# A change to a kernel

A Trainium2 kernel in raw Bass. Each change is traced through the code before it is run; then its result is given, and at the end why.

## The inputs

From the reference program:

~~~python
kernel_name = 'mk_audio_tower_d1_tok_audfeat256_r4_ce6d4f'
~~~

The reference program's inputs, by name, type and shape:

~~~text
x: float32 [8, 750, 64]
L0_tok_W_qry: float32 [64, 64]
L0_tok_W_key: float32 [64, 64]
L0_tok_v: float32 [64]
L0_tok_b: float32 [64]
L0_attn_q_weight: float32 [64, 64]
L0_ffn_gate_w: float32 [64, 16]
L0_ffn_gate_b: float32 [16]
L0_ffn_w1: float32 [16, 64, 128]
L0_ffn_w2: float32 [16, 64, 128]
L0_ffn_w3: float32 [16, 128, 64]
~~~

## The kernel

This version passes the check below. Parts that the changes do not touch are left out, as marked.

~~~python
from contextlib import ExitStack
import concourse.bass as bass
from concourse import mybir
F32 = mybir.dt.float32
F32R = mybir.dt.float32r
ALU = mybir.AluOpType
ACT = mybir.ActivationFunctionType
AX = mybir.AxisListType
NB, L, C = 8, 750, 64
WIN = 9
NW = L - WIN + 1
TW, NT = 108, 7
TL = NW - (NT - 1) * TW
KW = TW + WIN - 1
NPAIR = NB // 2
NWP = NT * TW
HALF = NW // 2
NQ = 372
BK = 4 * TW
SEG = 84
QW = 764
KXW = SEG * WIN
E, HID = 16, 128
TOK = NB * NW
CH, NCH = 496, 12
TOKP = CH * NCH
C_HALF = 4
YT = CH // 4
GB = NB // 2
NPE = E // 2
BIG = 3.0e38
AHEAD, DMA_AHEAD = 1, 16
def tile_n(t):
    return TW if t < NT - 1 else TL
def build(nc, x, wq_tok, wk_tok, v_tok, b_tok, q_weight, gate_w, gate_b, w1, w2, w3, out):
    ctx = ExitStack()
    place = [16512]
    def at(name, shape, dt=F32, offset=None):
        size = 4
        for n in shape[1:]:
            size *= n
        if offset is None:
            offset = place[0]
            place[0] += (size + 31) // 32 * 32
        return nc.alloc_sbuf_tensor_at(name, list(shape), dt, offset=offset)
# ... lines 46 to 60 left out
    w_f = [at(f"w{k}_f", [128, E * HID]) for k in (1, 2)]
    w_hi = [at(f"w{k}_hi", [128, E, HID], F32R) for k in (1, 2)]
    w_lo = [at(f"w{k}_lo", [128, E, HID], F32R) for k in (1, 2)]
# ... lines 64 to 68 left out
    x_t = at("x_t", [128, 2, L])
# ... lines 70 to 91 left out
    o_t = at("o_t", [C, NWP])
    assert place[0] <= t_base
    bn_c = at("bn_c", [TW, NT, C])
    assert place[0] <= a_end
    place[0] = t_base
    x3 = at("x3", [128, TOKP], F32R)
# ... lines 98 to 109 left out
    d_t = at("d_t", [NT * E, NB, TW])
    assert place[0] <= t_end
    place[0] = a_base
    sil = [at(f"sil{k}", [HID, CH]) for k in range(2)]
# ... lines 114 to 118 left out
    h2_c = at("h2_c", [YT, 4, C])
    fin = at("fin", [YT, 4, C])
    assert place[0] <= tail_base
    h2_d = nc.dram_tensor("h2_d", [TOKP, C], F32).ap()
    dt_d = nc.dram_tensor("dt_d", [E, TOKP], F32).ap()
    ps = ctx.enter_context(nc.psum_tensor("ps", [128, 8, 512], F32))
    def sem(name):
        return ctx.enter_context(nc.semaphore(name))
    tok_loaded, w_loaded, pool_const, dve_const, act_const = (
        sem(n) for n in ("tok_loaded", "w_loaded", "pool_const", "dve_const", "act_const"))
    sums_read = sem("sums_read")
    w_split = sem("w_split")
    x_loaded = [sem(f"x_loaded{p}") for p in range(NPAIR)]
    xt_ps, xt_sb, q_ps, q_sb, k_ps, k_sb = (sem(n) for n in ("xt_ps", "xt_sb", "q_ps", "q_sb", "k_ps", "k_sb"))
    sum_done, tanh_done, sc_ps, sc_sb, sct_ps, wt_copied = (
        sem(n) for n in ("sum_done", "tanh_done", "sc_ps", "sc_sb", "sct_ps", "wt_copied"))
    shifted, exp_done, wt_ready, band_ready, bt_ps = (
        sem(n) for n in ("shifted", "exp_done", "wt_ready", "band_ready", "bt_ps"))
    bt_sb, h_ps, h_sb = (sem(n) for n in ("bt_sb", "h_ps", "h_sb"))
    mean_ready, sq_ready, var_ready, rstd_ready, xn_ready = (
        sem(n) for n in ("mean_ready", "sq_ready", "var_ready", "rstd_ready", "xn_ready"))
    xs_loaded, kt_ps, khi_sb, klo_sb, qq_ps, qhi_sb, qlo_sb = (
        sem(n) for n in ("xs_loaded", "kt_ps", "khi_sb", "klo_sb", "qq_ps", "qhi_sb", "qlo_sb"))
    s_ps, sig_done, av_done, o_sb, ot_ps, h2_ready, h2_stored = (
        sem(n) for n in ("s_ps", "sig_done", "av_done", "o_sb", "ot_ps", "h2_ready", "h2_stored"))
    mean2, sq2, var2, rstd2, xn2_ready, x2t_ps, x2hi_sb, x2_ready, x3_stored = (
        sem(n) for n in ("mean2", "sq2", "var2", "rstd2", "xn2_ready", "x2t_ps", "x2hi_sb", "x2_ready", "x3_stored"))
    gate_ps, gate_sb, b_init, routed, rw_ready, disp_ready, dt_ps, dt_sb, dt_stored = (
        sem(n) for n in ("gate_ps", "gate_sb", "b_init", "routed", "rw_ready", "disp_ready", "dt_ps", "dt_sb",
                         "dt_stored"))
    pad_stored = sem("pad_stored")
    h_ready, sil_done, prod_done, out_done, scale_done, add_done, y_done, fin_done = (
        sem(n) for n in ("h_ready", "sil_done", "prod_done", "out_done", "scale_done", "add_done", "y_done",
                         "fin_done"))
    db_loaded = [sem(f"db_loaded{k}") for k in range(4)]
    h2_loaded, out_stored = sem("h2_loaded"), sem("out_stored")
    dve_step, pool_step = sem("dve_step"), sem("pool_step")
    out_rows = out.rearrange("b n c -> (b n) c")
    N_TOK_LOADS, N_W_LOADS = 2 * 2 + 2, 2 * 5 + 2
    block = ctx.enter_context(nc.Block())
    @block.sync
    def _(sp):
# ... lines 161 to 167 left out
        def load(dst, src):
            sp.dma_start(dst, src).then_inc(w_loaded, 16)
        for half in halves:
            load(qw_f[half, 0:C], q_weight)
            load(qw_f[half, C:128], q_weight)
            load(gw_f[half, :], gate_w)
            for w, dst in ((w1, w_f[0]), (w2, w_f[1])):
                load(dst[half, :].rearrange("d (e h) -> d e h", h=HID), w.rearrange("e d h -> d e h"))
        load(gb_row[:], gate_b.rearrange("(a e) -> a e", a=1).broadcast_to([TW, E]))
        load(w3_s[:], w3.rearrange("e h o -> h e o"))
        def stage_in(b, par):
            sp.wait_ge(xs_loaded, b * 32)
            for k in range(2):
                sp.dma_start(xs[par][:, :, k, :], xn_all[:, bass.ds(b, 1), :, :].rearrange("p a t c -> p (a t) c")
                             ).then_inc(xs_loaded, 16)
        def store_h2(b):
            sp.wait_ge(h2_ready, b + 1)
            rows = h2_d[bass.ds(b * NW, (NT - 1) * TW), :].rearrange("(t p) c -> p t c", p=TW)
            sp.dma_start(rows, h2_s[:, 0:NT - 1, :]).then_inc(h2_stored, 16)
            sp.dma_start(h2_d[bass.ds(b * NW + (NT - 1) * TW, TL), :], h2_s[0:TL, NT - 1, :]).then_inc(h2_stored, 16)
        def store_x3(b):
            sp.wait_ge(x2_ready, b + 1)
            sp.dma_start(x3[:, bass.ds(b * NW, NW)].bitcast(F32), x2_s[:, 0:NW].bitcast(F32)).then_inc(x3_stored, 16)
        def step(b, par, more, tail, lag):
            if lag:
                store_x3(b - 2)
            if tail:
                store_h2(b - 1)
            if more:
                sp.wait_ge(av_done, (b + 1) * NT)
                stage_in(b + 2, par)
        sp.wait_ge(sums_read, 1)
        sp.wait_ge(xn_ready, 1)
        sp.wait_ge(xt_sb, NPAIR)
        sp.wait_ge(k_ps, NPAIR)
        stage_in(0, 0)
        stage_in(1, 1)
        sp.wait_ge(xn_ready, NPAIR)
        sp.wait_ge(b_init, 1)
        sp.dma_start(h2_d[TOK:TOKP, :], zrow[0:TOKP - TOK, :]).then_inc(pad_stored, 16)
        sp.dma_start(dt_d[:, TOK:TOKP], zrow[:, 0:TOKP - TOK]).then_inc(pad_stored, 16)
        step(0, 0, True, False, False)
        step(1, 1, True, True, False)
        with sp.Fori(0, 2) as i:
            step(i * 2 + 2, 0, True, True, True)
            step(i * 2 + 3, 1, True, True, True)
        step(6, 0, False, True, True)
        step(7, 1, False, True, True)
        def store_dt(g):
            sp.wait_ge(dt_sb, g + 1)
            for b in range(g * GB, (g + 1) * GB):
                rows = bass.AP(dt_d.tensor, dt_d.offset + b * NW, [[TW, NT - 1], [TOKP, E], [1, TW]])
                sp.dma_start(rows, d_t[0:(NT - 1) * E, b, :]).then_inc(dt_stored, 16)
                sp.dma_start(dt_d[:, b * NW + (NT - 1) * TW:(b + 1) * NW],
                             d_t[(NT - 1) * E:NT * E, b, 0:TL]).then_inc(dt_stored, 16)
        def load_db(c, p):
            src = dt_d[2 * p:2 * p + 2, bass.ds(c * CH, CH)].unsqueeze(1).broadcast_to([2, C, CH])
            sp.dma_start(db[p % 4][:], src).then_inc(db_loaded[p % 4], 16)
        def load_h2(c):
            rows = h2_d[bass.ds(c * CH, CH), :].rearrange("(j p) c -> p j c", p=YT)
            sp.dma_start(h2_c[:, :, :], rows).then_inc(h2_loaded, 16)
        def chunk(c, late=False):
            for p in range(NPE):
                sp.wait_ge(scale_done, c * NPE + p - 3)
                load_db(c, p)
                if late and p == 4:
                    store_dt(1)
                if p == 6:
                    sp.wait_ge(fin_done, c + AHEAD)
                    sp.dma_start(out_rows[bass.ds((c - 1) * CH, CH), :].rearrange("(j p) c -> p j c", p=YT),
                                 fin[:, :, :]).then_inc(out_stored, 16)
                    load_h2(c)
# ... lines 240 to 270 left out
    def _(pool):
# ... lines 272 to 292 left out
        nc.gpsimd.affine_select(out=band[:], in_=band[:], compare_op=ALU.is_ge, fill=0.0, base=WIN - 1,
                                pattern=[[-1, 13 * WIN]], channel_multiplier=1).then_inc(pool_const, 1)
        def norm_a(p):
            h = h_all[:, bass.ds(p * 2, 2), :, :].rearrange("q b t c -> q (b t) c")
            pool.wait_ge(mean_ready, p + 1)
            nc.gpsimd.tensor_tensor(ln_c[:], h, ln_s[:, 0, :].unsqueeze(2).broadcast_to([TW, 2 * NT, C]),
                                    ALU.subtract).then_inc(pool_step, 1)
            pool.wait_ge(pool_step, p + 1)
            nc.gpsimd.tensor_tensor(ln_sq[:], ln_c[:], ln_c[:], ALU.mult).then_inc(sq_ready, 1)
        def bands(p):
            pool.wait_ge(wt_ready, p + 1)
            if p:
                pool.wait_ge(bt_ps, p * 4)
            m = band[:].rearrange("q (u r) -> q u r", r=WIN).unsqueeze(1).broadcast_to([TW, NT, 13, WIN])
            for b in range(2):
                f = wt[:, b, :, :].unsqueeze(2).broadcast_to([TW, NT, 13, WIN])
                nc.gpsimd.tensor_tensor(band_a[:, b * NT:(b + 1) * NT, :].rearrange("q n (u r) -> q n u r", r=WIN),
                                        f, m, ALU.mult).then_inc(band_ready, 1)
        def rstd_a(p):
            pool.wait_ge(var_ready, p + 1)
            nc.gpsimd.tensor_tensor(ln_s[:, 3, :], ln_s[:, 2, :], neg_half[:], ALU.pow).then_inc(rstd_ready, 1)
        for p in range(NPAIR):
            bands(p)
            if p > 1:
                rstd_a(p - 2)
            if p > 0:
                norm_a(p - 1)
        rstd_a(NPAIR - 2)
        norm_a(NPAIR - 1)
        rstd_a(NPAIR - 1)
        def centre(b):
            pool.wait_ge(mean2, b + 1)
            nc.gpsimd.tensor_tensor(bn_c[:], h2_s[:], bn_s[:, 0, :].unsqueeze(2).broadcast_to([TW, NT, C]),
                                    ALU.subtract).then_inc(pool_step, 1)
            pool.wait_ge(pool_step, b + NPAIR + 1)
            nc.gpsimd.tensor_tensor(bn_sq[:], bn_c[:], bn_c[:], ALU.mult).then_inc(sq2, 1)
        def normed(b):
            pool.wait_ge(var2, b + 1)
            nc.gpsimd.tensor_tensor(bn_s[:, 3, :], bn_s[:, 2, :], neg_half[:, 0:NT], ALU.pow).then_inc(rstd2, 1)
            pool.wait_ge(rstd2, b + 1)
            pool.wait_ge(x2t_ps, b + AHEAD)
            nc.gpsimd.tensor_tensor(xn2[:], bn_c[:].unsqueeze(2).broadcast_to([TW, NT, 2, C]),
                                    bn_s[:, 3, :].unsqueeze(2).unsqueeze(3).broadcast_to([TW, NT, 2, C]),
                                    ALU.mult).then_inc(xn2_ready, 1)
# ... lines 337 to 339 left out
        def chunk(c, first):
            for p in range(1, NPE):
                pool.wait_ge(scale_done, c * NPE + p + 1)
                pool.wait_ge(add_done, c * 7 + p - 1)
                if p < NPE - 1:
                    nc.gpsimd.tensor_tensor(acc[:], acc[:], res[p % 2][:], ALU.add).then_inc(add_done, 1)
                else:
                    if not first:
                        pool.wait_ge(y_done, c)
                    nc.gpsimd.tensor_tensor(acc_f[:], acc[:], res[p % 2][:], ALU.add).then_inc(add_done, 1)
# ... lines 350 to 357 left out
    def _(act):
        def twice(v):
            return v.rearrange("(a p b) -> a p b", a=1, b=1).broadcast_to([2, C, 1])
        halves = (slice(0, C), slice(C, 128))
        act.dma_start(b_col[:], twice(b_tok)).then_inc(tok_loaded, 16)
        act.dma_start(v_col[:], twice(v_tok)).then_inc(tok_loaded, 16)
        act.wait_ge(pool_const, 2)
        for half in halves:
            act.dma_start(wq_bd[half, half], wq_tok).then_inc(tok_loaded, 16)
            act.dma_start(wk_bd[half, half], wk_tok).then_inc(tok_loaded, 16)
        def tokens_out(p):
            act.wait_ge(xt_ps, p + 1)
            if p >= 2:
                act.wait_ge(k_ps, p - 1)
            bank = 6 * (p % 2)
            act.copy(x_t[:, p % 2, 0:BK], ps[:, bank, 0:BK])
            act.copy(x_t[:, p % 2, BK:L], ps[:, bank + 1, 0:L - BK]).then_inc(xt_sb, 1)
        def projected(p):
            act.wait_ge(q_ps, p + 1)
            if p == 0:
                act.wait_ge(tok_loaded, N_TOK_LOADS * 16)
            nc.scalar.activation(qb[:, p, 8:8 + NW].rearrange("q (h n) -> q h n", h=2), ps[:, 2:4, 0:HALF],
                                 ACT.Identity, bias=b_col[:]).then_inc(q_sb, 1)
            act.wait_ge(k_ps, p + 1)
            act.copy(kx[:, p, 0:L].rearrange("q (h n) -> q h n", h=2), ps[:, 4:6, 0:L // 2]).then_inc(k_sb, 1)
        def exps(p):
            act.wait_ge(shifted, p + 1)
            nc.scalar.activation(wt[:], wt[:], ACT.Exp).then_inc(exp_done, 1)
        def tanhs(p, i):
            act.wait_ge(sum_done, p * 3 + i + 1)
            v = th[:, p % 2, :].rearrange("q (r n) -> q r n", n=QW)[:, 3 * i:3 * i + 3, 8:8 + NW]
            nc.scalar.activation(v, v, ACT.Tanh).then_inc(tanh_done, 1)
        def scores_out(p):
            act.wait_ge(sc_ps, p + 1)
            if p:
                act.wait_ge(sct_ps, p)
            act.copy(sc_s[:, 0:NW].rearrange("q (h n) -> q h n", h=2), ps[0:96, 0:2, 0:HALF]).then_inc(sc_sb, 1)
        def bands_out(p):
            for b in range(2):
                for k in range(2):
                    n = 4 - k
                    act.wait_ge(bt_ps, p * 4 + 2 * b + k + 1)
                    last = act.copy(band_t[:, 7 * b + 4 * k:7 * b + 4 * k + n, :].rearrange("q t n -> q (t n)"),
                                    ps[0:KW, 4 + 2 * b + k, 0:n * TW])
            last.then_inc(bt_sb, 1)
        def sums_out(p):
            act.wait_ge(h_ps, p + 1)
            act.copy(h_all[:, 2 * p:2 * p + 2, :, :].rearrange("q b t c -> q b (t c)"),
                     ps[0:TW, 4:6, 0:NT * C]).then_inc(h_sb, 1)
        tokens_out(0)
        tokens_out(1)
        projected(0)
        tokens_out(2)
        projected(1)
        tanhs(0, 0)
        tokens_out(3)
        projected(2)
        tanhs(0, 1)
        projected(3)
        tanhs(0, 2)
        for p in range(NPAIR):
            more = p + 1 < NPAIR
            if p > 0:
                exps(p - 1)
            if more:
                tanhs(p + 1, 0)
            if p > 1:
                sums_out(p - 2)
            if more:
                tanhs(p + 1, 1)
            scores_out(p)
            if p > 0:
                bands_out(p - 1)
            if more:
                tanhs(p + 1, 2)
            if p == 1:
                act.wait_ge(w_loaded, N_W_LOADS * 16)
                act.copy(qw_r[:], qw_f[:]).then_inc(act_const, 1)
                act.copy(gw_r[:, 0, :], gw_f[:]).then_inc(act_const, 1)
                for k in range(2):
                    act.copy(w_hi[k][:].rearrange("d e h -> d (e h)"), w_f[k][:]).then_inc(act_const, 1)
        exps(NPAIR - 1)
        sums_out(NPAIR - 2)
        def key_hi(b, par, bank=4):
            act.wait_ge(kt_ps, b + 1)
            act.copy(k_hi[par][:, 0:BK], ps[:, bank, 0:BK])
            act.copy(k_hi[par][:, BK:NW], ps[:, bank + 1, 0:NW - BK]).then_inc(khi_sb, 1)
        def query_hi(b, par, bank=4):
            act.wait_ge(qq_ps, b + 1)
            act.copy(q_s[par][:].rearrange("q (h n) -> q h n", h=2), ps[:, bank:bank + 2, 0:NQ]).then_inc(qhi_sb, 1)
        def sigmoid(b, par, j, tail):
            n = (par + j) % 2
            act.wait_ge(s_ps, b * NT + j + 1)
            if j >= 2 or tail:
                act.wait_ge(av_done, b * NT + j - 1)
            nc.scalar.activation(att[n][0:tile_n(j)], ps[0:tile_n(j), 2 * n:2 * n + 2, 0:NQ],
                                 ACT.Sigmoid).then_inc(sig_done, 1)
        def x2_hi(b, bank=4):
            act.wait_ge(x2t_ps, b + 1 + AHEAD)
            act.wait_ge(x3_stored, b * 16 + DMA_AHEAD)
            act.wait_ge(gate_ps, b + AHEAD)
            act.copy(x2_s[:, 0:BK], ps[:, bank, 0:BK])
            act.copy(x2_s[:, BK:NW], ps[:, bank + 1, 0:NW - BK]).then_inc(x2hi_sb, 1)
        def dispatch_weights(g):
            act.wait_ge(routed, g + 1)
            nc.scalar.activation(r_w[:, 0, :], r_m[:, 2, :], ACT.Sigmoid, scale=-1.0)
            nc.scalar.activation(r_w[:, 1, :], r_m[:, 2, :], ACT.Sigmoid).then_inc(rw_ready, 1)
        def dispatch_out(g, bank):
            act.wait_ge(dt_ps, g + 1)
            act.copy(d_t[:, g * GB:(g + 1) * GB, :].rearrange("q b n -> q (b n)"), ps[0:NT * E, bank, 0:BK]
                     ).then_inc(dt_sb, 1)
        def step(b, par, prep, tail, lag):
            sigmoid(b, par, 0, tail)
            sigmoid(b, par, 1, tail)
            if lag:
                x2_hi(b - 2)
            sigmoid(b, par, 2, tail)
            sigmoid(b, par, 3, tail)
            if prep:
                key_hi(b + 1, 1 - par)
            else:
                dispatch_weights(0)
            sigmoid(b, par, 4, tail)
            sigmoid(b, par, 5, tail)
            if prep:
                query_hi(b + 1, 1 - par)
            sigmoid(b, par, 6, tail)
            if not prep:
                dispatch_out(0, 4)
        act.wait_ge(sums_read, 1)
# ... lines 488 to 490 left out
        sums_out(NPAIR - 1)
        step(0, 0, True, False, False)
        step(1, 1, True, True, False)
        with act.Fori(0, 2) as i:
            step(i * 2 + 2, 0, True, True, True)
            step(i * 2 + 3, 1, True, True, True)
        step(6, 0, True, True, True)
        step(7, 1, False, True, True)
        def silu(c, e, first):
            act.wait_ge(h_ready, c * E + e + 1)
            if not (first and e < 2):
                act.wait_ge(prod_done, c * E + e - 1)
            nc.scalar.activation(sil[e % 2][:], ps[:, e % 2, 0:CH], ACT.Silu).then_inc(sil_done, 1)
# ... lines 504 to 515 left out
                silu(c, e, False)
                if e == 3:
                    dispatch_out(1, 7)
        with act.Fori(3, NCH) as c:
            for e in range(E):
                silu(c, e, False)
    @block.tensor
    def _(pe):
        pe.wait_ge(pool_const, 11)
        def tokens_t(p):
            pe.wait_ge(x_loaded[p], 64)
            if p >= 2:
                pe.wait_ge(xt_sb, p - 1)
            for t in range(NT):
                n = TW if t < NT - 1 else L - t * TW
                bank, o = divmod(t, 4)
                last = nc.tensor.transpose(ps[:, 6 * (p % 2) + bank, o * TW:o * TW + n],
                                           xk[0:n, p, t, :, :].rearrange("q b c -> q (b c)"), ident[0:n, 0:n])
            last.then_inc(xt_ps, 1)
        def project_in(p):
            if p == 0:
                pe.wait_ge(tok_loaded, N_TOK_LOADS * 16)
            pe.wait_ge(xt_sb, p + 1)
            if p >= 1:
                pe.wait_ge(q_sb, p)
            for h in range(2):
                last = nc.tensor.matmul(ps[:, 2 + h, 0:HALF], wq_bd[:],
                                        x_t[:, p % 2, 4 + h * HALF:4 + (h + 1) * HALF], start=True, stop=True)
            last.then_inc(q_ps, 1)
            if p >= 1:
                pe.wait_ge(k_sb, p)
            for h in range(2):
                last = nc.tensor.matmul(ps[:, 4 + h, 0:L // 2], wk_bd[:],
                                        x_t[:, p % 2, h * (L // 2):(h + 1) * (L // 2)], start=True, stop=True)
            last.then_inc(k_ps, 1)
        tokens_t(0)
        for p in range(NPAIR):
            if p + 1 < NPAIR:
                tokens_t(p + 1)
            project_in(p)
        pe.wait_ge(q_sb, NPAIR)
        pe.wait_ge(k_sb, NPAIR)
        def token_scores(p, i):
            pe.wait_ge(tanh_done, p * 3 + i + 1)
            if i == 0 and p:
                pe.wait_ge(sc_sb, p)
            src = th[:, p % 2, :].rearrange("q (r n) -> q r n", n=QW)
            for h in range(2):
                for g in range(3):
                    last = nc.tensor.matmul(
                        ps[32 * g:32 * g + 32, h, 0:HALF], v_sel[:, i, :],
                        src[:, 3 * i + g, 8 + h * HALF:8 + (h + 1) * HALF], start=(i == 0), stop=(i == 2))
            if i == 2:
                last.then_inc(sc_ps, 1)
        def scores_t(p):
            pe.wait_ge(sc_sb, p + 1)
            if p:
                pe.wait_ge(wt_copied, p)
            for t in range(NT):
                bank, o = divmod(t, 4)
                last = nc.tensor.transpose(ps[0:TW, 2 + bank, o * 96:o * 96 + 96], sc_s[:, t * TW:(t + 1) * TW],
                                           ident[0:96, 0:96])
            last.then_inc(sct_ps, 1)
        def bands_t(p):
            if p:
                pe.wait_ge(h_sb, p)
            for b in range(2):
                pe.wait_ge(band_ready, 2 * p + b + 1)
                for k in range(2):
                    for t in range(4 * k, min(4 * k + 4, NT)):
                        o = t % 4
                        last = nc.tensor.transpose(ps[0:KW, 4 + 2 * b + k, o * TW:(o + 1) * TW],
                                                   band_a[:, b * NT + t, 0:KW], ident[0:TW, 0:TW])
                    last.then_inc(bt_ps, 1)
        def window_sums(p):
            pe.wait_ge(bt_sb, p + 1)
            for b in range(2):
                for t in range(NT):
                    k = tile_n(t) + WIN - 1
                    last = nc.tensor.matmul(ps[0:TW, 4 + b, t * C:(t + 1) * C], band_t[0:k, b * NT + t, :],
                                            xk[0:k, p, t, b, :], start=True, stop=True)
            last.then_inc(h_ps, 1)
        pe.wait_ge(dve_const, 3)
        for p in range(NPAIR):
            token_scores(p, 0)
            if p > 0:
                scores_t(p - 1)
            token_scores(p, 1)
            if p > 1:
                window_sums(p - 2)
            token_scores(p, 2)
            if p > 0:
                bands_t(p - 1)
        scores_t(NPAIR - 1)
        window_sums(NPAIR - 2)
        def key_t(b, par, lag=False, first=4):
            if lag:
                pe.wait_ge(x2_ready, b - 2)
            pe.wait_ge(xs_loaded, (b + 1) * 32)
            for t in range(NT):
                n = tile_n(t)
                bank, o = divmod(t, 4)
                last = nc.tensor.transpose(ps[:, first + bank, o * TW:o * TW + n],
                                           xs[par][0:n, t, :, :].rearrange("q k c -> q (k c)"), ident[0:n, 0:n])
            last.then_inc(kt_ps, 1)
        def query(b, par, first=4):
            pe.wait_ge(klo_sb, b + 1)
            for h in range(2):
                cols = slice(h * NQ, (h + 1) * NQ)
                nc.tensor.matmul(ps[:, first + h, 0:NQ], qw_r[:], k_hi[par][:, cols], start=True, stop=False)
                last = nc.tensor.matmul(ps[:, first + h, 0:NQ], qw_r[:], k_lo[par][:, cols], start=False, stop=True)
            last.then_inc(qq_ps, 1)
        def scores(b, par, j):
            n = (par + j) % 2
            m = tile_n(j)
            if j == 0:
                pe.wait_ge(qlo_sb, b + 1)
            for h in range(2):
                cols = slice(h * NQ, (h + 1) * NQ)
                for part in (k_hi, k_lo):
                    last = nc.tensor.matmul(ps[0:m, 2 * n + h, 0:NQ], part[par][:, j * TW:j * TW + m],
                                            q_s[par][:, cols], start=part is k_hi, stop=part is k_lo)
            last.then_inc(s_ps, 1)
        def values(b, par, j):
            n = (par + j) % 2
            m = tile_n(j)
            pe.wait_ge(sig_done, b * NT + j + 1)
            if j == 0:
                pe.wait_ge(o_sb, b)
            for h in range(2):
                last = nc.tensor.matmul(ps[h * C:(h + 1) * C, 6, 0:NQ], xs[par][0:m, j, 0, :], att[n][0:m, h, :],
                                        start=(j == 0), stop=(j == NT - 1))
            last.then_inc(av_done, 1)
        def back_waits(b, lag):
            if lag:
                pe.wait_ge(gate_sb, b - 1 + AHEAD)
            pe.wait_ge(o_sb, b + 1)
        def back(b):
            for t in range(NT):
                last = nc.tensor.transpose(ps[0:TW, 7, t * C:(t + 1) * C], o_t[:, t * TW:(t + 1) * TW],
                                           ident[0:C, 0:C])
            last.then_inc(ot_ps, 1)
        def norm_t(b, first=4):
            pe.wait_ge(xn2_ready, b + 1)
            if first == 6:
                pe.wait_ge(o_sb, NB)
                pe.wait_ge(gate_sb, b + AHEAD)
            for t in range(NT):
                n = tile_n(t)
                bank, o = divmod(t, 4)
                last = nc.tensor.transpose(ps[:, first + bank, o * TW:o * TW + n],
                                           xn2[0:n, t, :, :].rearrange("q k c -> q (k c)"), ident[0:n, 0:n])
            last.then_inc(x2t_ps, 1)
        def gates(b, lag=False):
            if lag:
                pe.wait_ge(h2_ready, b + 2)
            pe.wait_ge(x2_ready, b + 1)
            for t in range(NT):
                last = nc.tensor.matmul(ps[0:TW, 7, t * 2 * E:(t + 1) * 2 * E], x2_s[:, t * TW:(t + 1) * TW],
                                        gw_r[:].rearrange("d k e -> d (k e)"), start=True, stop=True)
            last.then_inc(gate_ps, 1)
        def dispatch_t(g, bank):
            pe.wait_ge(disp_ready, g + 1)
            for b in range(GB):
                last = nc.tensor.transpose(ps[0:NT * E, bank, b * TW:(b + 1) * TW],
                                           logit[:, g * GB + b, :, :].rearrange("q t e -> q (t e)"),
                                           ident[0:TW, 0:TW])
            last.then_inc(dt_ps, 1)
        def step(b, par, prep, tail, lag):
            scores(b, par, 0)
            scores(b, par, 1)
            if lag:
                norm_t(b - 2)
            values(b, par, 0)
            if tail:
                back_waits(b - 1, lag)
            scores(b, par, 2)
            if tail:
                back(b - 1)
            values(b, par, 1)
            scores(b, par, 3)
            if prep:
                key_t(b + 1, 1 - par, lag)
            values(b, par, 2)
            scores(b, par, 4)
            values(b, par, 3)
            scores(b, par, 5)
            if prep:
                query(b + 1, 1 - par)
            values(b, par, 4)
            scores(b, par, 6)
            if lag:
                gates(b - 2, True)
            values(b, par, 5)
            if not prep:
                pe.wait_ge(x2_ready, NB - 2)
                dispatch_t(0, 4)
            values(b, par, 6)
        key_t(0, 0, first=0)
        bands_t(NPAIR - 1)
        pe.wait_ge(act_const, 4)
        pe.wait_ge(dve_const, 4)
        query(0, 0, 0)
        window_sums(NPAIR - 1)
        pe.wait_ge(h_sb, NPAIR)
        step(0, 0, True, False, False)
        step(1, 1, True, True, False)
# ... lines 723 to 726 left out
        step(7, 1, False, True, True)
        pe.wait_ge(w_split, 1)
        def expert(c, e, first):
            k = e % 2
            if not (first and e < 2):
                pe.wait_ge(prod_done, c * E + e - 1)
            xc = x3[:, bass.ds(c * CH, CH)]
            for j in range(2):
                nc.tensor.matmul(ps[:, 2 * j + k, 0:CH], w_hi[j][:, e, :], xc, start=True, stop=False)
                last = nc.tensor.matmul(ps[:, 2 * j + k, 0:CH], w_lo[j][:, e, :], xc, start=False, stop=True)
            last.then_inc(h_ready, 1)
        def project(c, p, first):
            pe.wait_ge(prod_done, c * E + 2 * p + 2)
            if not (first and p < 2):
                pe.wait_ge(scale_done, c * NPE + p - 1)
            for k in range(2):
                e = 2 * p + k
                last = nc.tensor.matmul(ps[k * C:(k + 1) * C, 4 + p % 2, 0:CH], w3_s[:, e, :], prod[e % 4][:],
                                        start=True, stop=True)
            last.then_inc(out_done, 1)
        def collect(c):
            pe.wait_ge(add_done, c * 7 + 7)
            pe.wait_ge(fin_done, c + AHEAD)
            for j in range(4):
                last = nc.tensor.matmul(ps[0:YT, 6, j * C:(j + 1) * C], acc_f[:, j * YT:(j + 1) * YT], stack2[:],
                                        start=True, stop=True)
            last.then_inc(y_done, 1)
        def chunk(c, first=False, late=0):
            for p in range(NPE):
# ... lines 756 to 771 left out
                if p > 0:
                    project(c, p - 1, first)
                elif not first:
                    project(c - 1, NPE - 1, False)
                if p == 2 and not first:
                    collect(c - 1)
        chunk(0, first=True)
# ... lines 779 to 791 left out
    def _(dve):
        steps = [0]
        class Chain:
            def __init__(self, base):
                self.base, self.n = base, 0
            def link(self, ins):
                self.n += 1
                ins.then_inc(dve_step, 1)
                dve.wait_ge(dve_step, self.base + self.n)
        tt, ts = nc.vector.tensor_tensor, nc.vector.tensor_scalar
        nc.vector.memset(qb[:, :, 0:8], 0.0)
        nc.vector.memset(qb[:, :, 8 + NW:QW], 0.0)
        nc.vector.memset(kx[:, :, L:KXW], 0.0)
        nc.vector.memset(sc_s[:, NW:NWP], 0.0)
        nc.vector.memset(v_sel[:], 0.0).then_inc(dve_const, 1)
        for e in range(E):
            last = nc.vector.memset(rank[:, e:e + 1], float(E - e))
        last.then_inc(dve_const, 1)
        dve.wait_ge(dve_const, 2)
        dve.wait_ge(tok_loaded, N_TOK_LOADS * 16)
        for k in range(2):
            for i in range(3):
                last = nc.vector.tensor_copy(v_sel[k * C:(k + 1) * C, i, 3 * k + i:3 * k + i + 1],
                                             v_col[k * C:(k + 1) * C, :])
        last.then_inc(dve_const, 1)
        def sums(p, i):
            if i == 0:
                dve.wait_ge(q_sb, p + 1)
                dve.wait_ge(k_sb, p + 1)
            for g in range(3):
                r, o = 3 * g + i, (3 * i + g) * QW
                dst = th[:, p % 2, o + r:o + r + KXW].rearrange("q (s w) -> q s w", w=WIN)
                q = qb[:, p, r:r + KXW].rearrange("q (s w) -> q s w", w=WIN)
                k = kx[:, p, :].rearrange("q (s w) -> q s w", w=WIN)[:, :, r:r + 1]
                last = tt(dst, q, k.broadcast_to([128, SEG, WIN]), ALU.add)
            last.then_inc(sum_done, 1)
        def softmax_top(p):
            dve.wait_ge(sct_ps, p + 1)
            if p:
                dve.wait_ge(band_ready, 2 * p)
            for b in range(2):
                for k in range(2):
                    n = 4 - k
                    src = ps[0:TW, 2 + k, 0:n * 96].rearrange("q (t g i) -> q t g i", t=n, g=3)
                    last = nc.vector.tensor_copy(
                        wt[:, b, 4 * k:4 * k + n, :].rearrange("q t (g i) -> q t g i", g=3),
                        src[:, :, :, 3 * b:3 * b + 3])
            last.then_inc(wt_copied, 1)
            dve.wait_ge(wt_copied, p + 1)
            chain.link(nc.vector.tensor_reduce(wt_max[:], wt_rows, AX.X, ALU.max))
            tt(wt_rows, wt_rows, wt_max[:].unsqueeze(2).broadcast_to([TW, 2 * NT, WIN]), ALU.subtract
               ).then_inc(shifted, 1)
        def softmax_end(p):
            dve.wait_ge(exp_done, p + 1)
            chain.link(nc.vector.tensor_reduce(wt_sum[:], wt_rows, AX.X, ALU.add))
            chain.link(nc.vector.reciprocal(wt_sum[:], wt_sum[:]))
            tt(wt_rows, wt_rows, wt_sum[:].unsqueeze(2).broadcast_to([TW, 2 * NT, WIN]), ALU.mult
               ).then_inc(wt_ready, 1)
        def mean_a(p):
            dve.wait_ge(h_sb, p + 1)
            h = h_all[:, 2 * p:2 * p + 2, :, :].rearrange("q b t c -> q (b t) c")
            chain.link(nc.vector.tensor_reduce(ln_s[:, 1, :], h, AX.X, ALU.add))
            ts(ln_s[:, 0, :], ln_s[:, 1, :], 1.0 / C, None, ALU.mult).then_inc(mean_ready, 1)
        def var_a(p):
            dve.wait_ge(sq_ready, p + 1)
            chain.link(nc.vector.tensor_reduce(ln_s[:, 1, :], ln_sq[:], AX.X, ALU.add))
            ts(ln_s[:, 2, :], ln_s[:, 1, :], 1.0 / C, 1e-5, ALU.mult, ALU.add).then_inc(var_ready, 1)
        def normed_a(p):
            dve.wait_ge(rstd_ready, p + 1)
            tt(xn_all[:, 2 * p:2 * p + 2, :, :].rearrange("q b t c -> q (b t) c"), ln_c[:],
               ln_s[:, 3, :].unsqueeze(2).broadcast_to([TW, 2 * NT, C]), ALU.mult).then_inc(xn_ready, 1)
        wt_rows = wt[:].rearrange("q b t r -> q (b t) r")
        chain = Chain(0)
        for i in range(3):
            sums(0, i)
        for p in range(NPAIR):
            more = p + 1 < NPAIR
            if p > 0:
                softmax_top(p - 1)
                softmax_end(p - 1)
            if more and p > 0:
                dve.wait_ge(sc_ps, p)
            if more:
                sums(p + 1, 0)
            if p > 2:
                var_a(p - 3)
            if more:
                sums(p + 1, 1)
            if p > 2:
                normed_a(p - 3)
            if p > 1:
                mean_a(p - 2)
            if more:
                sums(p + 1, 2)
            if p == NPAIR - 2:
                dve.wait_ge(act_const, 4)
                tt(qw_r[C:128, :], qw_f[C:128, :], qw_r[C:128, :].bitcast(F32), ALU.subtract)
                tt(gw_r[:, 1, :], gw_f[:], gw_r[:, 0, :].bitcast(F32), ALU.subtract).then_inc(dve_const, 1)
                dve.wait_ge(sum_done, NPAIR * 3)
                for par in range(2):
                    nc.vector.memset(k_hi[par][:, NW:NWP].bitcast(F32), 0.0)
                    last = nc.vector.memset(k_lo[par][:, NW:NWP].bitcast(F32), 0.0)
                last.then_inc(sums_read, 1)
        softmax_top(NPAIR - 1)
        softmax_end(NPAIR - 1)
        var_a(NPAIR - 3)
        normed_a(NPAIR - 3)
        mean_a(NPAIR - 2)
        def pads():
            nc.vector.memset(x2_s[:, NW:NWP].bitcast(F32), 0.0)
            nc.vector.memset(x3[:, TOK:TOKP].bitcast(F32), 0.0)
            nc.vector.memset(zrow[:], 0.0)
            nc.vector.memset(o_t[:, NW:NWP], 0.0).then_inc(b_init, 1)
        def key_lo(b, par, bank=4):
            dve.wait_ge(khi_sb, b + 1)
            tt(k_lo[par][:, 0:BK], ps[:, bank, 0:BK], k_hi[par][:, 0:BK].bitcast(F32), ALU.subtract)
            tt(k_lo[par][:, BK:NW], ps[:, bank + 1, 0:NW - BK], k_hi[par][:, BK:NW].bitcast(F32), ALU.subtract
               ).then_inc(klo_sb, 1)
        def query_lo(b, par, bank=4):
            dve.wait_ge(qhi_sb, b + 1)
            low = q_s[par][C:128, :].rearrange("q (h n) -> q h n", h=2)
            tt(low, ps[C:128, bank:bank + 2, 0:NQ], low.bitcast(F32), ALU.subtract).then_inc(qlo_sb, 1)
        def attended(b):
            dve.wait_ge(av_done, (b + 1) * NT)
            dve.wait_ge(ot_ps, b + AHEAD)
            nc.vector.tensor_copy(o_t[:, 0:NQ], ps[0:C, 6, 0:NQ])
            nc.vector.tensor_copy(o_t[:, NQ:NW], ps[C:128, 6, 0:NW - NQ]).then_inc(o_sb, 1)
        def residual(b, chain):
            dve.wait_ge(ot_ps, b + 1 + AHEAD)
            dve.wait_ge(h2_stored, b * 32 + DMA_AHEAD)
            tt(h2_s[:], ps[0:TW, 7, 0:NT * C].rearrange("q (t c) -> q t c", c=C),
               h_all[:, bass.ds(b, 1), :, :].rearrange("q a t c -> q (a t) c"), ALU.add).then_inc(h2_ready, 1)
            dve.wait_ge(h2_ready, b + 1)
            chain.link(nc.vector.tensor_reduce(bn_s[:, 1, :], h2_s[:], AX.X, ALU.add))
            ts(bn_s[:, 0, :], bn_s[:, 1, :], 1.0 / C, None, ALU.mult).then_inc(mean2, 1)
        def variance(b, chain):
            dve.wait_ge(sq2, b + 1)
            chain.link(nc.vector.tensor_reduce(bn_s[:, 1, :], bn_sq[:], AX.X, ALU.add))
            ts(bn_s[:, 2, :], bn_s[:, 1, :], 1.0 / C, 1e-5, ALU.mult, ALU.add).then_inc(var2, 1)
        def x2_lo(b, bank=4):
            dve.wait_ge(x2hi_sb, b + 1)
            tt(x2_s[C:128, 0:BK], ps[C:128, bank, 0:BK], x2_s[C:128, 0:BK].bitcast(F32), ALU.subtract)
            tt(x2_s[C:128, BK:NW], ps[C:128, bank + 1, 0:NW - BK], x2_s[C:128, BK:NW].bitcast(F32), ALU.subtract
               ).then_inc(x2_ready, 1)
        def logits(b, chain):
            lg = logit[:, bass.ds(b, 1), :, :].rearrange("q a t e -> q (a t) e")
            dve.wait_ge(gate_ps, b + 1 + AHEAD)
            parts = ps[0:TW, 7, 0:NT * 2 * E].rearrange("q (t k e) -> q k t e", k=2, e=E)
            chain.link(tt(lg, parts[:, 0], gb_row[:].unsqueeze(1).broadcast_to([TW, NT, E]), ALU.add))
            tt(lg, parts[:, 1], lg, ALU.add).then_inc(gate_sb, 1)
        def route(g, part, chain):
            over = lambda v: v.unsqueeze(2).broadcast_to([TW, GB * NT, E])
            lg = logit[:, g * GB:(g + 1) * GB, :, :].rearrange("q b t e -> q (b t) e")
            rk = rank[:].unsqueeze(1).broadcast_to([TW, GB * NT, E])
            if part == 0:
                chain.link(nc.vector.tensor_reduce(r_m[:, 0, :], lg, AX.X, ALU.max))
                chain.link(tt(lg, lg, over(r_m[:, 0, :]), ALU.subtract))
                chain.link(nc.vector.scalar_tensor_tensor(r_b[:], lg, 0.0, rk, ALU.is_equal, ALU.mult))
            elif part == 1:
                chain.link(nc.vector.tensor_reduce(r_m[:, 1, :], r_b[:], AX.X, ALU.max))
                chain.link(tt(r_b[:], r_b[:], over(r_m[:, 1, :]), ALU.is_equal))
                chain.link(nc.vector.scalar_tensor_tensor(r_a[:], r_b[:], -BIG, lg, ALU.mult, ALU.add))
            elif part == 2:
                chain.link(nc.vector.tensor_reduce(r_m[:, 2, :], r_a[:], AX.X, ALU.max))
                chain.link(tt(r_a[:], r_a[:], over(r_m[:, 2, :]), ALU.is_equal))
                chain.link(tt(r_a[:], r_a[:], rk, ALU.mult))
            else:
                chain.link(nc.vector.tensor_reduce(r_m[:, 3, :], r_a[:], AX.X, ALU.max))
                tt(r_a[:], r_a[:], over(r_m[:, 3, :]), ALU.is_equal).then_inc(routed, 1)
        def dispatch(g, chain):
            dve.wait_ge(rw_ready, g + 1)
            dve.wait_ge(routed, g + 1)
            over = lambda v: v.unsqueeze(2).broadcast_to([TW, GB * NT, E])
            tt(r_b[:], r_b[:], over(r_w[:, 0, :]), ALU.mult)
            chain.link(tt(r_a[:], r_a[:], over(r_w[:, 1, :]), ALU.mult))
            tt(logit[:, g * GB:(g + 1) * GB, :, :].rearrange("q b t e -> q (b t) e"), r_b[:], r_a[:], ALU.add
               ).then_inc(disp_ready, 1)
        TAIL_LINKS, B_LINKS = 2, 3
        b_first = NPAIR * 5
        def step(b, par, prep, tail, lag, chain=None):
            if chain is None:
                chain = Chain(b_first if not lag else (b - 2) * B_LINKS + b_first + TAIL_LINKS)
                routing = False
            else:
                routing = True
            if tail:
                attended(b - 1)
            if routing and not prep:
                route(0, 3, chain)
            if lag:
                x2_lo(b - 2)
            if tail:
                residual(b - 1, chain)
            if routing and prep:
                dve.wait_ge(gate_sb, GB + AHEAD)
                route(0, 0, chain)
            if prep:
                key_lo(b + 1, 1 - par)
            if tail:
                variance(b - 1, chain)
            if routing and prep:
                route(0, 1, chain)
            if routing and not prep:
                dispatch(0, chain)
            if prep:
                query_lo(b + 1, 1 - par)
            if lag:
                logits(b - 2, chain)
            if routing and prep:
                route(0, 2, chain)
        key_lo(0, 0, 0)
        query_lo(0, 0, 0)
        var_a(NPAIR - 2)
        normed_a(NPAIR - 2)
        mean_a(NPAIR - 1)
        pads()
        key_lo(1, 1)
        var_a(NPAIR - 1)
        query_lo(1, 1)
        normed_a(NPAIR - 1)
        for k in range(2):
            last = tt(w_lo[k][:].rearrange("d e h -> d (e h)"), w_f[k][:],
                      w_hi[k][:].rearrange("d e h -> d (e h)").bitcast(F32), ALU.subtract)
        last.then_inc(w_split, 1)
        assert chain.n == b_first
        step(1, 1, True, True, False)
        with dve.Fori(0, 2) as i:
            step(i * 2 + 2, 0, True, True, True)
            step(i * 2 + 3, 1, True, True, True)
        chain = Chain(b_first + TAIL_LINKS + 4 * B_LINKS)
        step(6, 0, True, True, True, chain)
        step(7, 1, False, True, True, chain)
        attended(NB - 1)
        def product(c, e, first):
            dve.wait_ge(sil_done, c * E + e + 1)
            if not (first and e < 4):
                dve.wait_ge(out_done, c * NPE + e // 2 - 1)
            tt(prod[e % 4][:], sil[e % 2][:], ps[:, 2 + e % 2, 0:CH], ALU.mult).then_inc(prod_done, 1)
        def scale(c, p, first):
            dve.wait_ge(out_done, c * NPE + p + 1)
            dve.wait_ge(db_loaded[p % 4], (c * 2 + p // 4 + 1) * 16)
            if p >= 3:
                dve.wait_ge(add_done, c * 7 + p - 2)
            elif not first:
                dve.wait_ge(add_done, c * 7)
            dst = acc if p == 0 else res[p % 2]
            tt(dst[:], ps[:, 4 + p % 2, 0:CH], db[p % 4][:], ALU.mult).then_inc(scale_done, 1)
        def finish(c, first):
            dve.wait_ge(y_done, c + 1)
            dve.wait_ge(h2_loaded, (c + 1) * 16)
            if not first:
                dve.wait_ge(out_stored, c * 16 + DMA_AHEAD)
            tt(fin[:], ps[0:YT, 6, 0:4 * C].rearrange("q (j c) -> q j c", c=C), h2_c[:], ALU.add
               ).then_inc(fin_done, 1)
        def chunk(c, first=False, late=False):
            for p in range(NPE):
                product(c, 2 * p, first)
                product(c, 2 * p + 1, first)
                if p > 0:
                    scale(c, p - 1, first)
                elif not first:
                    scale(c - 1, NPE - 1, False)
                if first and p == 1:
# ... lines 1055 to 1057 left out
                if first and p == 3:
                    residual(NB - 1, chain)
                if first and p == 5:
                    variance(NB - 1, chain)
                if late and p == 0:
                    x2_lo(NB - 1, 6)
# ... lines 1064 to 1068 left out
                if late and p == 7:
                    dispatch(1, chain)
                if p == 3 and not first:
                    finish(c - 1, False)
        chunk(0, first=True)
# ... lines 1074 to 1079 left out
_INS = ["x", "L0_tok_W_qry", "L0_tok_W_key", "L0_tok_v", "L0_tok_b", "L0_attn_q_weight", "L0_ffn_gate_w",
        "L0_ffn_gate_b", "L0_ffn_w1", "L0_ffn_w2", "L0_ffn_w3"]
def kernel(**inputs):
# ... lines 1083 to 1088 left out
    for name in _INS:
        a = _np.ascontiguousarray(inputs[name])
        arrays[f"in_{name}"] = a
        args.append(nc.dram_tensor(f"in_{name}", a.shape, _mybir.dt.from_np(a.dtype), kind="ExternalInput").ap())
    out = nc.dram_tensor("out_0", (NB, NW, C), _mybir.dt.float32, kind="ExternalOutput").ap()
# ... lines 1094 to 1097 left out
~~~

## The check

Each version is built for the chip and then run in the instruction-level simulator with its race detector on. The run must end, and the outputs must be finite and agree with the reference within bounds. A version can fail by a data race, a semaphore race, a deadlock, NaN or inf, wrong values, a read of memory that it has not written, or a refusal by the build. The simulator fills memory that was never written with NaN and refuses most reads of bytes that still belong to an earlier tile.

## Change 1, to the kernel above

~~~diff
--- before.py
+++ after.py
@@ -128,6 +128,7 @@
         sem(n) for n in ("tok_loaded", "w_loaded", "pool_const", "dve_const", "act_const"))
     sums_read = sem("sums_read")
     w_split = sem("w_split")
+    xt_first = sem("xt_first")
     x_loaded = [sem(f"x_loaded{p}") for p in range(NPAIR)]
     xt_ps, xt_sb, q_ps, q_sb, k_ps, k_sb = (sem(n) for n in ("xt_ps", "xt_sb", "q_ps", "q_sb", "k_ps", "k_sb"))
     sum_done, tanh_done, sc_ps, sc_sb, sct_ps, wt_copied = (
@@ -198,16 +199,16 @@
                 stage_in(b + 2, par)
         sp.wait_ge(sums_read, 1)
         sp.wait_ge(xn_ready, 1)
-        sp.wait_ge(xt_sb, NPAIR)
         sp.wait_ge(k_ps, NPAIR)
         stage_in(0, 0)
         stage_in(1, 1)
-        sp.wait_ge(xn_ready, NPAIR)
         sp.wait_ge(b_init, 1)
         sp.dma_start(h2_d[TOK:TOKP, :], zrow[0:TOKP - TOK, :]).then_inc(pad_stored, 16)
         sp.dma_start(dt_d[:, TOK:TOKP], zrow[:, 0:TOKP - TOK]).then_inc(pad_stored, 16)
+        sp.wait_ge(xn_ready, 2)
         step(0, 0, True, False, False)
         step(1, 1, True, True, False)
+        sp.wait_ge(xn_ready, NPAIR)
         with sp.Fori(0, 2) as i:
             step(i * 2 + 2, 0, True, True, True)
             step(i * 2 + 3, 1, True, True, True)
@@ -314,12 +315,11 @@
         for p in range(NPAIR):
             bands(p)
             if p > 1:
+                norm_a(p - 2)
                 rstd_a(p - 2)
-            if p > 0:
-                norm_a(p - 1)
-        rstd_a(NPAIR - 2)
-        norm_a(NPAIR - 1)
-        rstd_a(NPAIR - 1)
+        for p in range(NPAIR - 2, NPAIR):
+            norm_a(p)
+            rstd_a(p)
         def centre(b):
             pool.wait_ge(mean2, b + 1)
             nc.gpsimd.tensor_tensor(bn_c[:], h2_s[:], bn_s[:, 0, :].unsqueeze(2).broadcast_to([TW, NT, C]),
@@ -367,8 +367,7 @@
             act.dma_start(wk_bd[half, half], wk_tok).then_inc(tok_loaded, 16)
         def tokens_out(p):
             act.wait_ge(xt_ps, p + 1)
-            if p >= 2:
-                act.wait_ge(k_ps, p - 1)
+            act.wait_ge(k_ps, p - 1)
             bank = 6 * (p % 2)
             act.copy(x_t[:, p % 2, 0:BK], ps[:, bank, 0:BK])
             act.copy(x_t[:, p % 2, BK:L], ps[:, bank + 1, 0:L - BK]).then_inc(xt_sb, 1)
@@ -404,8 +403,6 @@
             act.wait_ge(h_ps, p + 1)
             act.copy(h_all[:, 2 * p:2 * p + 2, :, :].rearrange("q b t c -> q b (t c)"),
                      ps[0:TW, 4:6, 0:NT * C]).then_inc(h_sb, 1)
-        tokens_out(0)
-        tokens_out(1)
         projected(0)
         tokens_out(2)
         projected(1)
@@ -419,6 +416,9 @@
             more = p + 1 < NPAIR
             if p > 0:
                 exps(p - 1)
+            if not more:
+                for k in range(2):
+                    act.copy(w_hi[k][:].rearrange("d e h -> d (e h)"), w_f[k][:]).then_inc(act_const, 1)
             if more:
                 tanhs(p + 1, 0)
             if p > 1:
@@ -434,8 +434,6 @@
                 act.wait_ge(w_loaded, N_W_LOADS * 16)
                 act.copy(qw_r[:], qw_f[:]).then_inc(act_const, 1)
                 act.copy(gw_r[:, 0, :], gw_f[:]).then_inc(act_const, 1)
-                for k in range(2):
-                    act.copy(w_hi[k][:].rearrange("d e h -> d (e h)"), w_f[k][:]).then_inc(act_const, 1)
         exps(NPAIR - 1)
         sums_out(NPAIR - 2)
         def key_hi(b, par, bank=4):
@@ -525,7 +523,7 @@
         def tokens_t(p):
             pe.wait_ge(x_loaded[p], 64)
             if p >= 2:
-                pe.wait_ge(xt_sb, p - 1)
+                pe.wait_ge(xt_first, p - 1)
             for t in range(NT):
                 n = TW if t < NT - 1 else L - t * TW
                 bank, o = divmod(t, 4)
@@ -535,7 +533,10 @@
         def project_in(p):
             if p == 0:
                 pe.wait_ge(tok_loaded, N_TOK_LOADS * 16)
-            pe.wait_ge(xt_sb, p + 1)
+            if p < 2:
+                pe.wait_ge(xt_first, p + 1)
+            else:
+                pe.wait_ge(xt_sb, p - 1)
             if p >= 1:
                 pe.wait_ge(q_sb, p)
             for h in range(2):
@@ -549,7 +550,9 @@
                                         x_t[:, p % 2, h * (L // 2):(h + 1) * (L // 2)], start=True, stop=True)
             last.then_inc(k_ps, 1)
         tokens_t(0)
-        for p in range(NPAIR):
+        project_in(0)
+        tokens_t(1)
+        for p in range(1, NPAIR):
             if p + 1 < NPAIR:
                 tokens_t(p + 1)
             project_in(p)
@@ -598,15 +601,13 @@
         pe.wait_ge(dve_const, 3)
         for p in range(NPAIR):
             token_scores(p, 0)
-            if p > 0:
-                scores_t(p - 1)
             token_scores(p, 1)
             if p > 1:
                 window_sums(p - 2)
             token_scores(p, 2)
             if p > 0:
                 bands_t(p - 1)
-        scores_t(NPAIR - 1)
+            scores_t(p)
         window_sums(NPAIR - 2)
         def key_t(b, par, lag=False, first=4):
             if lag:
@@ -807,6 +808,10 @@
         for e in range(E):
             last = nc.vector.memset(rank[:, e:e + 1], float(E - e))
         last.then_inc(dve_const, 1)
+        for p in range(2):
+            dve.wait_ge(xt_ps, p + 1)
+            nc.vector.tensor_copy(x_t[:, p, 0:BK], ps[:, 6 * p, 0:BK])
+            nc.vector.tensor_copy(x_t[:, p, BK:L], ps[:, 6 * p + 1, 0:L - BK]).then_inc(xt_first, 1)
         dve.wait_ge(dve_const, 2)
         dve.wait_ge(tok_loaded, N_TOK_LOADS * 16)
         for k in range(2):
@@ -866,13 +871,13 @@
             sums(0, i)
         for p in range(NPAIR):
             more = p + 1 < NPAIR
-            if p > 0:
-                softmax_top(p - 1)
-                softmax_end(p - 1)
             if more and p > 0:
                 dve.wait_ge(sc_ps, p)
             if more:
                 sums(p + 1, 0)
+            if p > 0:
+                softmax_top(p - 1)
+                softmax_end(p - 1)
             if p > 2:
                 var_a(p - 3)
             if more:
@@ -884,7 +889,7 @@
             if more:
                 sums(p + 1, 2)
             if p == NPAIR - 2:
-                dve.wait_ge(act_const, 4)
+                dve.wait_ge(act_const, 2)
                 tt(qw_r[C:128, :], qw_f[C:128, :], qw_r[C:128, :].bitcast(F32), ALU.subtract)
                 tt(gw_r[:, 1, :], gw_f[:], gw_r[:, 0, :].bitcast(F32), ALU.subtract).then_inc(dve_const, 1)
                 dve.wait_ge(sum_done, NPAIR * 3)
@@ -894,9 +899,6 @@
                 last.then_inc(sums_read, 1)
         softmax_top(NPAIR - 1)
         softmax_end(NPAIR - 1)
-        var_a(NPAIR - 3)
-        normed_a(NPAIR - 3)
-        mean_a(NPAIR - 2)
         def pads():
             nc.vector.memset(x2_s[:, NW:NWP].bitcast(F32), 0.0)
             nc.vector.memset(x3[:, TOK:TOKP].bitcast(F32), 0.0)
@@ -970,7 +972,7 @@
         b_first = NPAIR * 5
         def step(b, par, prep, tail, lag, chain=None):
             if chain is None:
-                chain = Chain(b_first if not lag else (b - 2) * B_LINKS + b_first + TAIL_LINKS)
+                chain = Chain((b - 2) * B_LINKS + b_first + TAIL_LINKS)
                 routing = False
             else:
                 routing = True
@@ -999,22 +1001,33 @@
                 logits(b - 2, chain)
             if routing and prep:
                 route(0, 2, chain)
+        def w_low(k):
+            return tt(w_lo[k][:].rearrange("d e h -> d (e h)"), w_f[k][:],
+                      w_hi[k][:].rearrange("d e h -> d (e h)").bitcast(F32), ALU.subtract)
+        dve.wait_ge(act_const, 4)
         key_lo(0, 0, 0)
         query_lo(0, 0, 0)
+        var_a(NPAIR - 3)
+        w_low(0)
+        normed_a(NPAIR - 3)
+        mean_a(NPAIR - 2)
+        dve.wait_ge(h_sb, NPAIR)
+        pads()
+        w_low(1).then_inc(w_split, 1)
+        key_lo(1, 1)
         var_a(NPAIR - 2)
+        query_lo(1, 1)
         normed_a(NPAIR - 2)
         mean_a(NPAIR - 1)
-        pads()
-        key_lo(1, 1)
+        attended(0)
         var_a(NPAIR - 1)
-        query_lo(1, 1)
+        assert chain.n == b_first
+        chain = Chain(b_first)
+        residual(0, chain)
+        key_lo(2, 0)
         normed_a(NPAIR - 1)
-        for k in range(2):
-            last = tt(w_lo[k][:].rearrange("d e h -> d (e h)"), w_f[k][:],
-                      w_hi[k][:].rearrange("d e h -> d (e h)").bitcast(F32), ALU.subtract)
-        last.then_inc(w_split, 1)
-        assert chain.n == b_first
-        step(1, 1, True, True, False)
+        query_lo(2, 0)
+        variance(0, chain)
         with dve.Fori(0, 2) as i:
             step(i * 2 + 2, 0, True, True, True)
             step(i * 2 + 3, 1, True, True, True)
~~~

### Trace

1. Hunks in order.
   - New semaphore `xt_first`.
   - SP: drops `xt_sb` NPAIR; `xn_ready` NPAIR moves after step 1, with `xn_ready` 2 before step 0.
   - Pool: `norm_a(p)` and `rstd_a(p)` run as pairs, two bands behind.
   - ACT: `tokens_out(0)` and `tokens_out(1)` are removed; the `w_hi` copies move to loop trip 3.
   - PE: `tokens_t` and `project_in` use `xt_first` or a rebased `xt_sb`; `project_in(0)` precedes `tokens_t(1)`; `scores_t(p)` moves to the end of trip p.
   - DVE: two `x_t` copies from banks 0, 1 and 6, 7; `sums(p+1,0)` precedes the softmax; `act_const` 4 becomes 2; the A-phase tail is interleaved with `w_low`, `pads`, and the body of the former step 1.

2. Token path. DVE waits `xt_ps` 1, reads banks 0 and 1, writes `x_t[:,0]`, and raises `xt_first` to 1. Then `xt_ps` 2, banks 6 and 7, `x_t[:,1]`, `xt_first` 2. PSUM reads by VectorE into fp32 SBUF are legal. PE runs `tokens_t(0)`, `project_in(0)` (`xt_first` 1), `tokens_t(1)`, `tokens_t(2)` (`xt_first` 1, banks 0 and 1 free), `project_in(1)` (`xt_first` 2), `tokens_t(3)` (`xt_first` 2, banks 6 and 7 free). `project_in(0)` uses banks 2 to 5, so it meets neither DVE read.

3. Does the rebased `xt_sb` count fit? ACT now increments it only in `tokens_out(2)` and `tokens_out(3)`, giving 1 and 2. `pe.wait_ge(xt_sb, p - 1)` asks for 1 at p=2 and 2 at p=3. ACT waits `k_ps` 1 and 2 before overwriting `x_t[:,0]` and `x_t[:,1]`, so the projections of pairs 0 and 1 have finished reading. SP's dropped wait for 4 would never have been met; `k_ps` 4 follows the last read of `x_t` and, through `project_in(3)`, both sets of copies.

4. Can the start lock up? `project_in(0)` needs `tok_loaded`, which depends on ACT DMAs behind `pool_const` 2, and the first DVE copy, which needs only `tokens_t(0)`. The second copy needs `tokens_t(1)`, after `project_in(0)`. DVE's `v_sel` work comes later, and PE asks for `dve_const` 3 only after all projections. No cycle forms.

5. Middle trip p=2. DVE waits `sc_ps` 2 and writes `th` half 1 by `sums(3,0)`; pair 1 was the previous user of that half and is scored. `softmax_top(1)` then waits `sct_ps` 2, from `scores_t(1)` at the end of PE trip 1. That transpose needs `sc_sb` 2 and `wt_copied` 1, the latter from DVE trip 1. Before it, `bands_t(0)` needs `band_ready` 2, from Pool's `bands(0)` behind `softmax_end(0)` in DVE trip 1. ACT trip 2 starts with `exps(1)`, which needs the softmax just reached, then `tanhs(3,0)`, whose sum is already made. Nothing looks forward to its own result.

6. Last trip p=3. There are no sums; `softmax_top(2)` needs `sct_ps` 3 from PE trip 2. PE then runs scores of pair 3, `window_sums(1)`, `bands_t(2)`, and `scores_t(3)` with `sc_sb` 4 and `wt_copied` 3. Banks 2 and 3 are rewritten only after the preceding softmax copy. `key_t(0,0,first=0)` writes banks 0 and 1 behind the `sc_sb` 4 wait in `scores_t(3)`.

7. Pool order: bands 0, 1, 2, then norm and rstd 0, bands 3, norm and rstd 1, then pairs 2 and 3. Could `bands(3)` starve? `norm_a(0)` needs `mean_ready` 1 from DVE trip 2; `rstd_a(0)` needs `var_ready` 1 from DVE trip 3, whose `var_a(0)` needs `sq_ready` 1 from the `norm_a(0)` before it. `softmax_top(3)` asks for `band_ready` 6, already given by bands 2. It does not starve.
   Overwriting `ln_c` in `norm_a(p)` is held by `mean_ready` p+1, and DVE issues each `mean_a(p)` after `normed_a(p-1)`. The Trainium skill describes VectorE as strict FIFO with completion-attached semaphore updates; explicit chain waits cover the statistics.

8. Weights. `act_const` 2 covers `qw_r` and `gw_r`, exactly the ACT copies that the DVE subtraction reads. The `w_hi` copies follow the `w_loaded` wait of ACT trip 1. DVE waits `act_const` 4 before either `w_low`, and PE before `query(0,0,0)`. `w_low(1)` signals `w_split` after `w_low(0)` on the same FIFO. ACT can reach the copies after `exps(2)`; that depends on nothing in the later DVE tail.

9. DVE tail. `query_lo(0)` permits step 0. `var_a(1)` needs pool `norm_a(1)`, after `bands(3)`; `bands(3)` needs `softmax_end(3)`, already issued. The wait for `h_sb` 4 precedes `pads`, as the old `mean_a(3)` did. `key_lo(1,1)` gets b=1, staged from pair 0. `attended(0)` needs step 0's seven `av_done`; `residual(0)` needs `back(0)`, which needs `o_sb` 1. `key_lo(2,0)` needs the staging of b=2, and SP has `xn_ready` 2 by then. SP's `xn_ready` 4 comes only after b=3 is staged, while DVE reaches `normed_a(3)` after `key_lo(2,0)`. The loop stages b=4 to 7 behind that wait. All source pairs are ready.

10. Link count. Softmax gives 12, means 4, variances 4: 20 at `assert chain.n == b_first`. `residual(0)` and `variance(0)` make 22. The loop bases for b=2 and b=3 are 22 and 25, matching two tail links and three per step. `pool_step` is 4 after phase A, so `centre(0)` waiting for 5 is right.

11. New overlap in lifetime: `residual(0)` writes `h2_s` and `bn_s`, and its `mean2` lets Pool write `bn_c` and `bn_sq`, while `normed_a(3)` still reads `ln_c` and `ln_s`. Do these share bytes? The offsets in lines 70 to 91 are left out. `var_a(3)` has already consumed `ln_sq` before `mean2`, and Pool writes `xn2` only after `var2`, past `normed_a(3)`. ACT `att` writes, the `xs` restaging, and `o_t` pads already coexisted with live `ln_c` in the earlier order. Only those four B-phase buffers remain undecided, and no printed line shows them aliased.

12. Weighing. Counts, banks and wait cycles close on the printed lines. The riskiest new access is Pool's `bn_c` write beside DVE's `ln_c` read; only the unseen layout could make it a race. The riskiest visible one, PE reusing banks 0 and 1 after the DVE token copy, is closed by `pe.wait_ge(xt_first, p - 1)`. The forecast is a pass, with the hidden overlay as the reservation.

Verdict before the run: it passes the check (chance of passing: 77 in 100).

### Result

The version passed the check.

## Why change 1 passed

A near version failed with a semaphore race:

~~~text
SemaphoreRace: PE (I-1337) waits for semaphore $112 xt_sb >= 2, which can be met by DVE (I-2942) (incremented it to 2) and also by Activation (I-692) (incremented it to 3): on hardware the wait may pass after either.
~~~

From that version to this one:

~~~diff
--- before.py
+++ after.py
@@ -129,4 +129,5 @@
     sums_read = sem("sums_read")
     w_split = sem("w_split")
+    xt_first = sem("xt_first")
     x_loaded = [sem(f"x_loaded{p}") for p in range(NPAIR)]
     xt_ps, xt_sb, q_ps, q_sb, k_ps, k_sb = (sem(n) for n in ("xt_ps", "xt_sb", "q_ps", "q_sb", "k_ps", "k_sb"))
@@ -199,14 +200,14 @@
         sp.wait_ge(sums_read, 1)
         sp.wait_ge(xn_ready, 1)
-        sp.wait_ge(xt_sb, NPAIR)
         sp.wait_ge(k_ps, NPAIR)
         stage_in(0, 0)
         stage_in(1, 1)
-        sp.wait_ge(xn_ready, NPAIR)
         sp.wait_ge(b_init, 1)
         sp.dma_start(h2_d[TOK:TOKP, :], zrow[0:TOKP - TOK, :]).then_inc(pad_stored, 16)
         sp.dma_start(dt_d[:, TOK:TOKP], zrow[:, 0:TOKP - TOK]).then_inc(pad_stored, 16)
+        sp.wait_ge(xn_ready, 2)
         step(0, 0, True, False, False)
         step(1, 1, True, True, False)
+        sp.wait_ge(xn_ready, NPAIR)
         with sp.Fori(0, 2) as i:
             step(i * 2 + 2, 0, True, True, True)
@@ -523,5 +524,5 @@
             pe.wait_ge(x_loaded[p], 64)
             if p >= 2:
-                pe.wait_ge(xt_sb, p - 1)
+                pe.wait_ge(xt_first, p - 1)
             for t in range(NT):
                 n = TW if t < NT - 1 else L - t * TW
@@ -533,5 +534,8 @@
             if p == 0:
                 pe.wait_ge(tok_loaded, N_TOK_LOADS * 16)
-            pe.wait_ge(xt_sb, p + 1)
+            if p < 2:
+                pe.wait_ge(xt_first, p + 1)
+            else:
+                pe.wait_ge(xt_sb, p - 1)
             if p >= 1:
                 pe.wait_ge(q_sb, p)
@@ -808,5 +812,5 @@
             dve.wait_ge(xt_ps, p + 1)
             nc.vector.tensor_copy(x_t[:, p, 0:BK], ps[:, 6 * p, 0:BK])
-            nc.vector.tensor_copy(x_t[:, p, BK:L], ps[:, 6 * p + 1, 0:L - BK]).then_inc(xt_sb, 1)
+            nc.vector.tensor_copy(x_t[:, p, BK:L], ps[:, 6 * p + 1, 0:L - BK]).then_inc(xt_first, 1)
         dve.wait_ge(dve_const, 2)
         dve.wait_ge(tok_loaded, N_TOK_LOADS * 16)
~~~

The easiest place to break was the handover of `x_t`, now filled by two engines. DVE copies pairs 0 and 1, ACT copies pairs 2 and 3.

In the near version DVE's second copy ended in `.then_inc(xt_sb, 1)`, the semaphore ACT also raises. The message has PE's wait for 2 met by DVE (to 2) or by Activation (to 3). The waiting line is likely `pe.wait_ge(xt_sb, p + 1)` at p=1, and the ACT increment is likely `tokens_out(2)`. That copy waits only for `xt_ps` 3 and `k_ps` 1, neither of which follows DVE's second copy. With ACT first, the count could reach 2 while `x_t[:, 1]` is still unwritten (that order was not run).

The diff also drops SP's `xt_sb` wait and moves its `xn_ready` waits, which the message does not concern. By the code, `sp.wait_ge(xn_ready, NPAIR)` before `step(0, ...)` would hold back the staging of b=2 that `key_lo(2, 0)` needs, while `normed_a(3)` comes after it on DVE; the near run reported only the semaphore race.

Here DVE ends in `.then_inc(xt_first, 1)`. `tokens_t(2)` and `tokens_t(3)` wait for `xt_first` 1 and 2, as do `project_in(0)` and `project_in(1)`. Only ACT raises `xt_sb`, and `project_in(2)` and `project_in(3)` wait for 1 and 2. In the kernel before the change ACT alone raised `xt_sb`, in program order. The deciding rule is the message's: a wait must not be satisfiable by either of two increments of different engines that nothing orders.

The trace in hindsight. The forecast was right. Steps 2 and 3 decided it by tracing `xt_first` 1 and 2 and `xt_sb` 1 and 2, though neither asked whether unordered engines could meet one wait.

Step 11 is false in "xs restaging, and `o_t` pads already coexisted with live `ln_c` in the earlier order": `sp.wait_ge(xn_ready, NPAIR)` stood before `step(0, ...)`, so restaging followed `normed_a(3)`; only the first staging coexisted. Also false there is "Only those four B-phase buffers remain undecided": `attended(0)` now writes `o_t[:, 0:NQ]` before `normed_a(3)` too. The recounted 12 + 4 + 4 = 20 links and the 22 and 25 bases hold.

Step 11's aliasing doubt rested on left-out lines; the pass shows no race on this simulated layout and settles nothing about the chip.

To carry over. When some trips of a producer move to another engine, list for each consumer wait every increment that can reach its value, and check that the increments it does not count are ordered after the wait or after those it counts, or that the new engine's go to their own semaphore with rebased counts.
